# A change to a kernel

A Trainium2 kernel in raw Bass. Each change is traced through the code before it is run; then its result is given, and at the end why.

## The inputs

From the reference program:

~~~python
kernel_name = 'mk_seq_postln_d1_jaxref_r4_0bc02e'
~~~

The reference program's inputs, by name, type and shape:

~~~text
L0_attn_x: float32 [2, 2048, 256]
L0_attn_Wq: float32 [1024, 256]
L0_attn_Wk: float32 [1024, 256]
L0_attn_Wv: float32 [1024, 256]
L0_attn_Wo: float32 [256, 1024]
L0_attn_Wg: float32 [16, 256]
L0_attn_Wb: float32 [16, 256]
L0_attn_cq_w: float32 [1024, 1, 4]
L0_attn_cq_b: float32 [1024]
L0_attn_ck_w: float32 [1024, 1, 4]
L0_attn_ck_b: float32 [1024]
L0_attn_cv_w: float32 [1024, 1, 4]
L0_attn_cv_b: float32 [1024]
L0_ffn_gate_w: float32 [64, 256]
L0_ffn_gate_b: float32 [64]
L0_ffn_w1: float32 [64, 176, 256]
L0_ffn_w2: float32 [64, 256, 176]
L0_ffn_w3: float32 [64, 176, 256]
L0_ffn_ws1: float32 [352, 256]
L0_ffn_ws2: float32 [256, 352]
L0_ffn_ws3: float32 [352, 256]
~~~

## The kernel

This version passes the check below. Parts that the changes do not touch are left out, as marked.

~~~python
from contextlib import ExitStack
import concourse.bass as bass
from concourse import mybir
F32 = mybir.dt.float32
I32 = mybir.dt.int32
U32 = mybir.dt.uint32
ALU = mybir.AluOpType
ACT = mybir.ActivationFunctionType
AX = mybir.AxisListType
NB, T, D = 2, 2048, 256
H, HD = 16, 64
NPAIR = H // 2
NT = T // 128
NTOK = NB * T
NTILE = NB * NT
C = 64
TAPS = 4
E, K, CAP, I = 64, 6, 128, 176
SI = 2 * I
NSLOT = E * CAP
EPS = 1e-5
NEG = -1e30
BIG = 3e38
C_ID, C_INCL, C_SUF, C_MASK, C_STRICT, C_ONES, C_FLAG, C_TOK, C_EBASE, C_OFF, C_EYE, C_LATER, C_END = (
    0, 128, 256, 384, 448, 576, 704, 720, 721, 785, 849, 1105, 1122)
def view(t, offset, *dims, parts=None):
    row = t[:, :].ap[0][0] if len(t.shape) == 2 else t[tuple([slice(None)] * len(t.shape))].ap[0][0]
    first, count = parts or (0, t.shape[0])
    return bass.AP(t, first * row + offset, [[row, count], *[list(d) for d in dims]])
LATENCY = 0.3
ENGINES = ("pe", "dve", "act", "pool", "sp")
COST = {"pe": 0.107, "dve": 0.34, "act": 0.27, "pool": 0.65, "sp": 0.1, "gather": 1.04}
class Queue:
    BEFORE = 2
    def __init__(self, nc, ctx, tag, tiles, split):
        self.split = split
        self.nc, self.ctx, self.tag, self.U = nc, ctx, tag, tiles
        self.lists, self.names, self.sems, self.per = {}, {}, {}, {}
        self.gpsimd_dmas, self.found = set(), None
        self.waits = ctx.enter_context(nc.semaphore(f"{tag}_waits"))
    def sem(self, key):
        if key not in self.sems:
            self.sems[key] = self.ctx.enter_context(self.nc.semaphore(f"{self.tag}_{key}"))
            self.per[key] = 0
        return self.sems[key]
    def before(self, key):
        return 0 if key in self.gpsimd_dmas else self.BEFORE
    def op(self, stream, slot, tile, eng, name, fn, after=(), cost=None, dma=False):
        key = f"{name}{tile % self.U}" if dma else f"{stream}_{eng}"
        self.sem(key)
        if dma and eng == "pool":
            self.gpsimd_dmas.add(key)
        inc = 16 if dma else 1
        self.per[key] += inc
        self.lists.setdefault((stream, slot), []).append(
            (eng, fn, tile, tuple(after), key, inc, cost or COST["gather" if dma and eng == "pool" else eng], name))
        if name:
            self.names[(name, tile % self.U)] = (key, self.per[key], tile)
    def order(self, streams):
        if self.found:
            return self.found
        finished = {}
        free = dict.fromkeys(ENGINES, 0.0)
        for body in range(4):
            order = {eng: [] for eng in ENGINES}
            self.begins = max(free.values())
            lines = {(s, eng): [] for eng in ENGINES for s in streams}
            for slot in range(self.U):
                for s in streams:
                    for x in self.lists.get((s, slot), []):
                        lines[s, x[0]].append(x)
            while any(lines.values()):
                best = None
                for rank, s in enumerate(streams):
                    for eng in ENGINES:
                        if not lines[s, eng]:
                            continue
                        x = lines[s, eng][0]
                        tile = x[2] + body * self.U
                        start = free[eng]
                        for ref in x[3]:
                            name, _, back = ref.partition("-")
                            wanted = tile - int(back or 0)
                            at = self.names[name, wanted % self.U][2]
                            if wanted >= at:
                                start = max(start, finished.get((name, wanted), 1e9))
                        if best is None or (start, rank) < best[:2]:
                            best = (start, rank, s, eng, x)
# ... lines 89 to 94 left out
                if name:
                    finished[name, x[2] + body * self.U] = start + x[6] + (2.5 if x[5] == 16 else LATENCY)
        self.found, self.period = order, max(free.values()) - self.begins
        return order
    def emit(self, eng, handle, streams, c, keep=lambda tile: True):
        waited = {}
        for fn, tile, after, key, inc, *_ in self.order(streams)[eng]:
            if keep(tile):
                needs = {}
                for ref in after:
# ... lines 105 to 113 left out
                    if least > waited.get(sem_key, 0):
                        needs[sem_key] = waited[sem_key] = least
                values = [(sem_key, c.body * self.per[sem_key] + least) for sem_key, least in needs.items()]
                for sem_key, value in values:
                    handle.wait_ge(self.sems[sem_key], value)
# ... lines 119 to 124 left out
class Place:
    def __init__(self, pair, group, groups):
        self.pair, self.group = pair, group
        self.body = pair * groups + group
def gates_phase(nc, a, s):
    sem = s.sem
    with ExitStack() as own:
        gz = own.enter_context(nc.sbuf_tensor("gz", [128, NTILE, 32], F32))
        ga = own.enter_context(nc.sbuf_tensor("ga", [128, NTILE * 32], F32))
        ge = own.enter_context(nc.sbuf_tensor("ge", [128, NTILE * 32], F32))
        wgb = own.enter_context(nc.sbuf_tensor("wgb", [128, 2, 32], F32))
        xs = [own.enter_context(nc.sbuf_tensor(f"xs{i}", [128, 2, 512], F32)) for i in range(2)]
        rows = own.enter_context(nc.sbuf_tensor("rows", [128, 4, 128], F32))
        erows = own.enter_context(nc.sbuf_tensor("erows", [128, 4, 128], F32))
        pz = [own.enter_context(nc.psum_tensor(f"pz{i}", [128, 512], F32)) for i in range(2)]
        pg = own.enter_context(nc.psum_tensor("pg", [128, 512], F32))
        ps = own.enter_context(nc.psum_tensor("ps", [128, 512], F32))
        pr = own.enter_context(nc.psum_tensor("pr", [128, 512], F32))
# ... lines 143 to 148 left out
        def _(sp):
            sp.dma_start(s.const[:, :], a["const"]).then_inc(d_c, 16)
            sp.dma_start(wgb[:, :, :], a["wgb"]).then_inc(d_w, 16)
            with sp.Fori(0, 4) as q:
                for i in range(2):
                    sp.wait_ge(mm, q * 16 + 8 + 8 * i)
                    sp.dma_start(xs[i][:, :, :], a["xt"][:, :, bass.ds((q * 2 + i) * 512, 512)]).then_inc(d_x[i], 16)
            sp.dma_start(s.xt[:, :, :, :], a["xt"].rearrange("p c (b t) -> p c b t", b=NB)).then_inc(d_xt, 16)
            sp.wait_ge(dve, 8)
            sp.wait_ge(act, 4)
            for k in range(4):
                b, j = k // 2, k % 2 * 8
                sp.dma_start(bass.AP(s.gi_rows, j * NPAIR * 512 + b * 256, [[512, 8 * NPAIR], [128, 2], [1, 128]]),
                             rows[:, k, :]).then_inc(out, 16)
                sp.dma_start(bass.AP(s.eg_rows, j * NPAIR * 512 + b * 128, [[512, 8 * NPAIR], [256, 2], [1, 128]]),
                             erows[:, k, :]).then_inc(out, 16)
            sp.wait_ge(out, 128)
            sp.wait_ge(d_xt, 16)
        @block.tensor
        def _(pe):
            pe.wait_ge(d_c, 16)
            pe.wait_ge(d_w, 16)
            pe.sem_inc(mm, 16)
            with pe.Fori(0, 4) as q:
                for i in range(2):
                    pe.wait_ge(d_x[i], q * 16 + 16)
                    pe.wait_ge(ev, q * 2 + 1 + i)
                    for t in range(4):
                        for c in range(2):
                            pe.matmul(pz[i][:, t * 32:t * 32 + 32], xs[i][:, c, t * 128:t * 128 + 128], wgb[:, c, :],
                                      start=(c == 0), stop=(c == 1)).then_inc(mm, 1)
            g = view(gz, 0, (32, NTILE), (1, H))
            pe.wait_ge(dve, 3)
            pe.matmul(pg[:, :], s.const[:, C_INCL:C_INCL + 128], g, start=True, stop=True).then_inc(tr, 1)
            pe.matmul(ps[:, :], s.const[:, C_SUF:C_SUF + 128], g, start=True, stop=True).then_inc(tr, 1)
            pe.wait_ge(dve, 4)
            for k in range(4):
                pe.transpose(pr[:, k * 128:k * 128 + 128], ga[:, k * 128:k * 128 + 128],
                             s.const[:, C_ID:C_ID + 128]).then_inc(tr, 1)
        @block.vector
        def _(ve):
            ve.sem_inc(ev, 2)
            with ve.Fori(0, 4) as q:
                for i in range(2):
                    ve.wait_ge(mm, q * 16 + 24 + 8 * i)
                    ve.tensor_copy(gz[:, bass.ds((q * 2 + i) * 4, 4), :],
                                   pz[i][:, 0:128].rearrange("p (t g) -> p t g", t=4)).then_inc(ev, 1)
            z = view(gz, 0, (1, NTILE * 32))
            ve.wait_ge(ev, 10)
            ve.tensor_scalar(ga[:, :], z, -1.0, None, ALU.mult).then_inc(dve, 1)
            ve.wait_ge(dve, 1)
            ve.tensor_tensor(ga[:, :], ga[:, :], z, ALU.max).then_inc(dve, 1)
            ve.wait_ge(act, 2)
            ve.scalar_tensor_tensor(z, z, 0.0, ge[:, :], ALU.min, ALU.subtract).then_inc(dve, 1)
            ve.wait_ge(tr, 1)
            gi = ga[:, 0:NTILE * H]
            ve.tensor_copy(gi, pg[:, :]).then_inc(dve, 1)
            lb = view(gz, H, (32, NTILE), (1, H))
            ve.wait_ge(dve, 4)
            ve.tensor_tensor(s.cs[:, :, :], lb, view(ga, 0, (H, NTILE), (1, H)), ALU.subtract).then_inc(dve, 1)
            ve.wait_ge(tr, 2)
            ve.tensor_tensor(s.kd[:, :, :], lb, ps[:, :].rearrange("p (t h) -> p t h", h=H), ALU.add).then_inc(dve, 1)
            ve.wait_ge(tr, 6)
            ve.tensor_copy(view(rows, 0, (1, 512)), pr[:, :]).then_inc(dve, 1)
            ve.memset(s.minus_half[:, :], -0.5).then_inc(dve, 1)
        @block.scalar
        def _(ac):
            ac.wait_ge(dve, 2)
            ac.activation(ge[:, :], ga[:, :], ACT.Exp, scale=-1.0).then_inc(act, 1)
            ac.wait_ge(act, 1)
            ac.activation(ge[:, :], ge[:, :], ACT.Ln, bias=1.0).then_inc(act, 1)
            ac.wait_ge(dve, 6)
            ac.activation(s.kd[:, :, :], s.kd[:, :, :], ACT.Exp).then_inc(act, 1)
            ac.wait_ge(dve, 7)
            ac.activation(view(erows, 0, (1, 512)), view(rows, 0, (1, 512)), ACT.Exp).then_inc(act, 1)
class Memory:
    pass
def softless_rstd(op, name, dst, mv, eps, minus_half, after):
    op("pool", f"{name}_eps", lambda e, c: e.tensor_scalar(dst[:, :], mv[:, 1:2], EPS, None, ALU.add), after, .3)
    op("pool", name, lambda e, c: e.tensor_tensor(dst[:, :], dst[:, :], minus_half[:, :], ALU.pow), (f"{name}_eps",), .3)
def loops(nc, own, Q, streams, outer, inner, finish=None):
    block = own.enter_context(nc.Block())
    def program(eng):
        def _(handle):
            with handle.Fori(0, outer) as i:
                with handle.Fori(0, inner) as j:
                    Q.emit(eng, handle, streams, Place(i, j, inner))
            Q.emit(eng, handle, streams, Place(outer, 0, inner), keep=lambda tile: tile < 0)
            if finish:
                finish(eng, handle)
        return _
    for eng, on in (("pe", block.tensor), ("dve", block.vector), ("act", block.scalar),
                    ("pool", block.gpsimd), ("sp", block.sync)):
        on(program(eng))
def stores_done(Q, bodies, *names):
    def finish(eng, handle):
        if eng == "sp":
            for name in names:
                for k in range(Q.U):
                    key = f"{name}{k}"
                    late = Q.per[key] if Q.names[(name, k)][2] < 0 else 0
                    handle.wait_ge(Q.sems[key], (bodies + Q.before(key)) * Q.per[key] + late)
    return finish
def start_queue(nc, Q, fills, more=lambda ve, sem, done: done, loads=()):
    with ExitStack() as own:
        filled = own.enter_context(nc.semaphore(f"{Q.tag}_filled"))
        loaded = own.enter_context(nc.semaphore(f"{Q.tag}_loaded"))
        block = own.enter_context(nc.Block())
        @block.sync
        def _(sp):
            for dst, src in loads:
                sp.dma_start(dst, src).then_inc(loaded, 16)
            if loads:
                sp.wait_ge(loaded, 16 * len(loads))
        @block.vector
        def _(ve):
            for dst, value in fills:
                ve.memset(dst, value).then_inc(filled, 1)
            ve.wait_ge(filled, len(fills))
            ve.wait_ge(filled, more(ve, filled, len(fills)))
            for key, per in Q.per.items():
                if Q.before(key):
                    ve.sem_inc(Q.sems[key], Q.before(key) * per)
U = 8
LAG_K, LAG_B, LAG_C = 1, 6, 7
SUB = 16
BLOCK = SUB * C + SUB
MATRIX = C // SUB * BLOCK
PER_GROUP = 4 * 2 * MATRIX
def half(i):
    return (64 * i, 64)
def delta_phase(nc, a, s):
    with ExitStack() as own:
        def sb(name, cols):
            return own.enter_context(nc.sbuf_tensor(f"delta_{name}", [128, cols], F32))
        def many(name, cols):
            return [sb(f"{name}{i}", cols) for i in range(U)]
        BH = 4 * C
# ... lines 287 to 313 left out
        S = sb("S", NB * C)
        def bank(n, banks=1):
            return own.enter_context(nc.psum_tensor(f"delta_{n}", [128, 512 * banks], F32))
# ... lines 317 to 319 left out
        Q = Queue(nc, own, "dl", U, ("pe", "pool", "sp"))
        ident = s.const[:, C_ID:C_ID + 128]
        QKV = ((1, "k"), (2, "v"), (0, "q"))
        def projected(m):
            return p_b[:, 0:256] if m == 0 else p_a[:, 256 * (m - 1):256 * m]
        for k in range(U):
            def op(eng, name, fn, after=(), cost=None, k=k, **kw):
                Q.op("A", k, k, eng, name, fn, after, cost, **kw)
            last = (f"-{U}",)
            if k == 0:
# ... lines 330 to 366 left out
            for tap in (2, 1, 0):
                for m, n in QKV:
                    ym = view(y, m * 256, (128, NB), (1, 128))
                    to = view(kq[k % 2], 256, (128, NB), (1, 128)) if (n, tap) == ("q", 0) else ym
                    op("dve", f"conv_{n}{tap}", lambda e, c, m=m, tap=tap, ym=ym, to=to: e.scalar_tensor_tensor(
                        to, view(hist, m * 262 + tap, (131, NB), (1, 128)),
                        cw[:, m * 5 + tap:m * 5 + tap + 1], ym, ALU.mult, ALU.add),
                        (f"hist_{n}", f"conv_{n}{tap + 1}") + (("ga1-2", "kqg-2") if (n, tap) == ("q", 0) else ()), .4)
            for m, n in QKV[:2]:
# ... lines 376 to 381 left out
            op("pool", "mask", lambda e, c, k=k: e.tensor_tensor(
                view(rm[k % 2], 0, (C, 4), (1, C)), view(rm[k % 2], 0, (C, 4), (1, C)),
                view(s.const, C_MASK, (0, 4), (1, C)), ALU.add), ("R",))
            op("pool", "arg", lambda e, c, k=k: e.tensor_tensor(
                view(rm[k % 2], 0, (2 * C, NB), (C, 2), (1, C)), view(rm[k % 2], 0, (2 * C, NB), (C, 2), (1, C)),
                view(s.cs, (c.group * U + k) * H + c.pair * 2, (NT * H, NB), (1, 2), (0, C)), ALU.add), ("mask",))
            op("act", "exp", lambda e, c, k=k: e.activation(
                view(ex[k % 2], 1, (C + 1, 4), (1, C)), view(rm[k % 2], 0, (C, 4), (1, C)), ACT.Exp),
# ... lines 390 to 393 left out
        for slot in range(U):
            tile = slot - LAG_K
            k = tile % U
            def op(eng, name, fn, after=(), cost=None, slot=slot, tile=tile, **kw):
                Q.op("K", slot, tile, eng, name, fn, after, cost, **kw)
            op("pool", "sq", lambda e, c, k=k: e.tensor_tensor(sq[:, :], kv[k][:, 0:256], kv[k][:, 0:256], ALU.mult),
               ("kv", "ss-1"))
            op("dve", "ss", lambda e, c: e.tensor_reduce(
                norm2[:, :], sq[:, :].rearrange("p (g d) -> p g d", d=HD), AX.X, ALU.add), ("sq", "rnorm-1"))
            op("pool", "clip", lambda e, c: e.tensor_scalar(norm2[:, :], norm2[:, :], 1e-24, None, ALU.max), ("ss",), .2)
            op("pool", "rnorm", lambda e, c: e.tensor_tensor(
# ... lines 405 to 438 left out
        for slot, tile in ((1, -1), (5, 3)):
            def op(eng, name, fn, after=(), cost=None, slot=slot, tile=tile, **kw):
                Q.op("I", slot, tile, eng, name, fn, after, cost, **kw)
            part = tile % U // 4
            op("sp", "BR", lambda e, c, part=part: e.dma_start(
# ... lines 444 to 460 left out
        for slot in range(U):
            tile = slot - LAG_B
            k = tile % U
            x = xd[k % 2]
            def op(eng, name, fn, after=(), cost=None, slot=slot, tile=tile):
                Q.op("B", slot, tile, eng, name, fn, after, cost)
            t = tile
            last = t // 4 * 4 + 3 - t
# ... lines 469 to 473 left out
            def products(name, dst, lhs, rhs, after):
                for g in range(4):
                    for ch in range(2):
                        op("pe", name if g + ch == 4 else None, lambda e, c, g=g, ch=ch: e.matmul(
                            view(dst, g * C, (1, C), parts=half(ch)), view(lhs[0], lhs[1] + g * C, (1, C), parts=half(ch)),
                            view(rhs[0], rhs[1] + g * C, (1, C), parts=half(ch)), start=True, stop=True), after)
# ... lines 480 to 491 left out
        for slot in range(U):
            tile = slot - LAG_C
            k = tile % U
            def op(eng, name, fn, after=(), cost=None, slot=slot, tile=tile, **kw):
                Q.op("C", slot, tile, eng, name, fn, after, cost, **kw)
            if tile == 0:
                op("dve", "S_start", lambda e, c: e.tensor_scalar(
                    S[:, :], S[:, :], s.const[:, bass.ds(c.group * U + C_FLAG, 1)], None, ALU.mult), ("S1-1",))
            for ch in range(2):
# ... lines 501 to 533 left out
                for b in range(NB):
                    op("dve", f"S{ch}" if b else None, lambda e, c, b=b, ch=ch, k=k: e.scalar_tensor_tensor(
                        view(S, b * C, (1, C)), view(S, b * C, (1, C)),
                        view(eg[k], (b * 2 + ch) * (C + 1) + C, (1, 1)), view(p_ks, 512 + 128 + b * C, (1, C)),
                        ALU.mult, ALU.add), (f"ds{ch}", "EG"))
                for b in range(NB):
                    for h in range(2):
# ... lines 541 to 547 left out
            op("sp", "OUT", lambda e, c, slot=slot, k=k: e.dma_start(
                bass.AP(s.ot, (c.body * U + slot) * 128 * 256, [[256, 128], [1, 256]]), o[k % 2][:, :]),
                ("out",), dma=True)
        def more(ve, sem, done):
            for t in eg:
                ve.memset(view(t, 0, (C + 1, 4), (1, 1)), 1.0).then_inc(sem, 1)
            return done + U
# ... lines 555 to 557 left out
        start_queue(nc, Q, [(t[:, :], 0.0) for t in zeros], more, cleared)
        loops(nc, own, Q, ("C", "I", "A", "B", "K"), NPAIR, NT // U, stores_done(Q, NPAIR * NT // U, "OUT"))
def mix_phase(nc, a, s):
    U = 4
    with ExitStack() as own:
        def sb(name, cols, dt=F32):
            return own.enter_context(nc.sbuf_tensor(f"mix_{name}", [128, cols], dt))
        def two(name, cols, dt=F32):
            return [sb(f"{name}{i}", cols, dt) for i in range(2)]
# ... lines 567 to 576 left out
        slot, tok = two("slot", 8, I32), two("tok", 1, I32)
        tokf = sb("tokf", 1)
        gate, ht = sb("gate", SP3), sb("ht", SP3)
        mhalf = s.minus_half
        def bank(n):
            return own.enter_context(nc.psum_tensor(f"mix_{n}", [128, 512], F32))
        p_y = [bank("p_y0"), bank("p_y1")]
        p_tt, p_g, p_c, p_h1, p_h3, p_z = bank("p_tt"), bank("p_g"), bank("p_c"), bank("p_h1"), bank("p_h3"), bank("p_z")
        Q = Queue(nc, own, "mx", U, ("dve", "pool"))
        ident = s.const[:, C_ID:C_ID + 128]
        for slot_ in range(U):
            k = slot_ % 2
            def op(eng, name, fn, after=(), cost=None, slot_=slot_, **kw):
                Q.op("P", slot_, slot_, eng, name, fn, after, cost, **kw)
            row = lambda c, t=slot_: c.pair * T + (c.group * U + t) * 128
            op("sp", "OT", lambda e, c, k=k, t=slot_: e.dma_start(
# ... lines 593 to 597 left out
            for p in range(NPAIR):
                op("pe", "yproj" if p == NPAIR - 1 else None, lambda e, c, p=p, k=k: e.matmul(
                    p_y[k][:, 0:D], ot[k][:, p * 128:p * 128 + 128], wo[:, p * D:p * D + D],
                    start=(p == 0), stop=(p == NPAIR - 1)), ("OT", "res-2"), .44)
            op("dve", "res", lambda e, c, k=k: e.tensor_tensor(y1[k][:, :], p_y[k][:, 0:D], xr[k][:, :], ALU.add),
               ("yproj", "XR", "x1-2"))
            op("dve", "st", lambda e, c, k=k: e.bn_stats(st[:, :], y1[k][:, :]), ("res",))
            op("dve", "mv", lambda e, c, k=k: e.bn_aggr(mv[k][:, :], st[:, :]), ("st", "x1-2"), .15)
        for slot_ in range(U):
            tile = slot_ - 1
            k = tile % 2
            def op(eng, name, fn, after=(), cost=None, slot_=slot_, tile=tile, **kw):
                Q.op("N", slot_, tile, eng, name, fn, after, cost, **kw)
            softless_rstd(op, "rstd", rstd, mv[k], EPS, mhalf, ("mv", "x1-1"))
            op("dve", "x1", lambda e, c, k=k: e.tensor_scalar(
                x1[k][:, :], y1[k][:, :], mv[k][:, 0:1], rstd[:, 0:1], ALU.subtract, ALU.mult),
                ("rstd", "X1-2", "x1tr-2", "xz-2"))
            op("sp", "X1", lambda e, c, k=k, d=tile: e.dma_start(
                bass.AP(s.x1, (c.body * U + (d + 1)) * 128 * D, [[D, 128], [1, D]]), x1[k][:, :]), ("x1",), dma=True)
            for ch in range(2):
                op("pe", "x1tr" if ch else None, lambda e, c, ch=ch, k=k: e.transpose(
# ... lines 619 to 621 left out
        for slot_ in range(U):
            tile = slot_ - 2
            k = tile % 2
            def op(eng, name, fn, after=(), cost=None, stream="R", slot_=slot_, tile=tile, **kw):
                narrow = stream == "R" and eng == "dve"
                Q.op(stream, slot_, tile, eng, name, fn, after, 0.15 if narrow else cost, **kw)
            for ch in range(2):
                op("pe", "logits" if ch else None, lambda e, c, ch=ch, k=k: e.matmul(
                    p_g[:, 0:E], x1t[k][:, ch * 128:ch * 128 + 128], gw[:, ch * E:ch * E + E],
                    start=(ch == 0), stop=(ch == 1)), ("x1t", "escore-1"))
            op("dve", "negmax", lambda e, c: e.tensor_reduce(negmax[:, :], p_g[:, 0:E], AX.X, ALU.max, negate=True),
               ("logits", "escore-1"))
            op("act", "escore", lambda e, c, k=k: e.activation(
                score[k][:, :], p_g[:, 0:E], ACT.Exp, bias=negmax[:, 0:1], accum_out=expsum[:, 0:1]), ("negmax", "wk-2", "rsum-1"))
            op("dve", "rsum", lambda e, c: e.reciprocal(rsum[:, :], expsum[:, :]), ("escore",))
            op("dve", "score", lambda e, c, k=k: e.tensor_scalar(
                score[k][:, :], score[k][:, :], rsum[:, 0:1], None, ALU.mult), ("rsum",))
            op("dve", "biased", lambda e, c, k=k: e.tensor_tensor(biased[:, 0:E], score[k][:, :], gb[:, :], ALU.add), ("score",))
            op("dve", "m8", lambda e, c: e.max(m8[:, :], biased[:, 0:E]), ("biased",))
            op("dve", "m6", lambda e, c: e.tensor_copy(m6[:, 0:K], m8[:, 0:K]), ("m8",))
            op("dve", "rep", lambda e, c: e.match_replace(rep[:, :], m6[:, :], biased[:, :], -BIG), ("m6",))
            op("dve", "mask", lambda e, c, k=k: e.tensor_tensor(mask[k][:, :], rep[:, 0:E], biased[:, 0:E], ALU.not_equal),
               ("rep", "counts-2", "keep-2"))
            def sop(*args, **kw):
                op(*args, stream="F", **kw)
            for name, wt, dst in (("up1", ws1, p_h1), ("up3", ws3, p_h3)):
                for piece in range(3):
                    for ch in range(2):
                        sop("pe", name if piece * 2 + ch == 5 else None,
                           lambda e, c, wt=wt, dst=dst, piece=piece, ch=ch, k=k: e.matmul(
                               dst[:, piece * 128:piece * 128 + 128],
                               wt[:, ch * SP3 + piece * 128:ch * SP3 + piece * 128 + 128],
                               x1t[k][:, ch * 128:ch * 128 + 128], start=(ch == 0), stop=(ch == 1)),
                           ("x1t", "h-1"))
            sop("act", "tanh", lambda e, c: e.activation(gate[:, :], p_h1[:, 0:SP3], ACT.Tanh, scale=0.5), ("up1", "h-1"))
            sop("dve", "silu", lambda e, c: e.scalar_tensor_tensor(
                gate[:, :], gate[:, :], 1.0, p_h1[:, 0:SP3], ALU.add, ALU.mult), ("tanh",))
            sop("dve", "h", lambda e, c: e.scalar_tensor_tensor(
                ht[:, :], gate[:, :], 0.5, p_h3[:, 0:SP3], ALU.mult, ALU.mult), ("silu", "up3", "down-1"))
            for piece in range(3):
                sop("pe", "down" if piece == 2 else None, lambda e, c, piece=piece: e.matmul(
                    p_z[:, 0:D], ht[:, piece * 128:piece * 128 + 128], ws2[:, piece * D:piece * D + D],
                    start=(piece == 0), stop=(piece == 2)), ("h", "xz-1"), .44)
            sop("dve", "xz", lambda e, c, k=k, d=tile: e.tensor_tensor(
                view(s.xz, (c.body * U + (d + 4)) * D, (1, D)), p_z[:, 0:D], x1[k][:, :], ALU.add), ("down", "x1"))
        for slot_ in range(U):
            tile = slot_ - 3
            k = tile % 2
            def op(eng, name, fn, after=(), cost=None, slot_=slot_, tile=tile, **kw):
                Q.op("S", slot_, tile, eng, name, fn, after, 0.17 if eng == "dve" else cost, **kw)
            op("pe", None, lambda e, c, k=k: e.matmul(p_c[:, 64:128], s.const[:, C_STRICT:C_STRICT + 128], mask[k][:, :],
                                                 start=True, stop=True), ("mask", "cnt-1"))
            op("pe", "counts", lambda e, c, k=k: e.matmul(p_c[:, 128:192], s.const[:, C_ONES:C_ONES + 128], mask[k][:, :],
                                                     start=True, stop=True), ("mask", "cnt-1"))
            if tile == 0:
                op("dve", "cnt_start", lambda e, c: e.tensor_scalar(
                    cnt[:, :], cnt[:, :], s.const[:, bass.ds(c.body + C_FLAG, 1)], None, ALU.mult), ("cnt-1",))
            op("dve", "pos", lambda e, c: e.tensor_tensor(pos[:, :], p_c[:, 64:128], cnt[:, :], ALU.add),
               ("counts", "cnt_start" if tile == 0 else "cnt-1"))
            op("dve", "cnt", lambda e, c: e.tensor_tensor(cnt[:, :], p_c[:, 128:192], cnt[:, :], ALU.add), ("pos",))
            op("dve", "keep", lambda e, c, k=k: e.scalar_tensor_tensor(
                keep[:, :], pos[:, :], float(CAP), mask[k][:, :], ALU.is_lt, ALU.mult), ("cnt",))
            op("dve", "back", lambda e, c: e.tensor_tensor(pos[:, :], s.ebase[:, :], pos[:, :], ALU.subtract), ("keep",))
            op("dve", "val", lambda e, c: e.tensor_tensor(val[:, :], pos[:, :], keep[:, :], ALU.mult), ("back",))
            op("dve", "wk", lambda e, c, k=k: e.tensor_tensor(wk[:, :], score[k][:, :], keep[:, :], ALU.mult), ("val",))
            op("dve", "v8", lambda e, c: e.max(v8[:, :], val[:, :]), ("wk",))
            op("dve", "slot", lambda e, c, k=k: e.tensor_scalar(
                slot[k][:, :], v8[:, :], -1.0, float(NSLOT), ALU.mult, ALU.add), ("v8", "scattered-2"))
            op("dve", "slot_g", lambda e, c, k=k, d=tile: e.tensor_scalar(
                view(s.gslot, (c.body * U + (d + 4)) * 8, (1, 8)), slot[k][:, :], float(NSLOT - 1), float(CAP), ALU.min, ALU.add), ("slot",))
            for i in range(K):
                op("dve", f"w{i}", lambda e, c, i=i: e.scalar_tensor_tensor(
                    junk[:, :], val[:, :], v8[:, i:i + 1], wk[:, :], ALU.is_equal, ALU.mult,
                    accum_out=w6[:, i:i + 1]), ("slot_g",) + ((f"w{i - 1}",) if i else ()))
            op("dve", "w6", lambda e, c, d=tile: e.tensor_copy(
                view(s.gweight, (c.body * U + (d + 4)) * 8, (1, K)), w6[:, 0:K]), (f"w{K - 1}",))
            op("dve", "tok", lambda e, c, k=k: e.tensor_copy(tok[k][:, :], tokf[:, :]), ("scattered-2",))
            op("dve", "tokf", lambda e, c: e.tensor_scalar(tokf[:, :], tokf[:, :], 128.0, None, ALU.add), ("tok",))
            for i in range(K):
                op("pool", "SC", lambda e, c, i=i, k=k: e.indirect_dma_start(
                    out=s.tok.ap(), out_offset=bass.IndirectOffsetOnAxis(ap=slot[k][:, i:i + 1], axis=0),
                    in_=tok[k][:, :], in_offset=None, bounds_check=NSLOT - 1, oob_is_err=False),
                    ("slot", "tok"), dma=True)
            op("sp", "scattered", None, ("SC",))
        def more(ve, sem, done):
            ve.tensor_scalar(tokf[:, :], s.const[:, C_TOK:C_TOK + 1], -384.0, None, ALU.add).then_inc(sem, 1)
            return done + 1
        start_queue(nc, Q, [(t[:, :], 0.0) for t in (*x1t, *x1, *y1, *mv, *score, *mask, wk, val)] + [(cnt[:, :], 1e6), (m6[:, :], -BIG / 2), (biased[:, :], -BIG / 2)],
                    more, [(wo[:, :], a["wo"]), (gw[:, :], a["gw"]), (ws1[:, :], a["ws1"]), (ws3[:, :], a["ws3"]),
                           (ws2[:, :], a["ws2"]),
                           (gb[:, :], bass.AP(a["gb"].tensor, 0, [[0, 128], [1, E]])),
                           (s.tok.ap().rearrange("(p n) o -> p (n o)", p=128), a["zeros"])])
        bodies = NTILE // U
        loops(nc, own, Q, ("N", "S", "R", "F", "P"), NB, NT // U, stores_done(Q, bodies, "X1", "SC"))
def expert_phase(nc, a, s):
    U = 4
    with ExitStack() as own:
        def sb(name, cols, dt=F32):
            return own.enter_context(nc.sbuf_tensor(f"expert_{name}", [128, cols], dt))
        def several(name, cols, dt=F32):
            return [sb(f"{name}{i}", cols, dt) for i in range(U)]
        REST = I - 128
        tokens, by_expert, as_float = sb("tokens", E, I32), sb("by_expert", CAP, I32), sb("as_float", CAP)
        idx, xb, xbt = several("idx", 1, I32), several("xb", D), several("xbt", D)
        w13, w2a, w2b = several("w13", 2 * SI), several("w2a", D), several("w2b", D)
        gate, he, het, yb = several("eg", I), several("he", I), several("het", 256), several("yb", D)
        def bank(n):
            return own.enter_context(nc.psum_tensor(f"expert_{n}", [128, 512], F32))
        p_xt, p_h, p_ht, p_yb = bank("p_xt"), [bank("p_eh0"), bank("p_eh1")], bank("p_ht"), bank("p_yb")
        Q = Queue(nc, own, "ex", U, ("pool",))
        ident = s.const[:, C_ID:C_ID + 128]
        for k in range(U):
            def op(eng, name, fn, after=(), cost=None, k=k, **kw):
                Q.op("X", k, k, eng, name, fn, after, cost, **kw)
            op("sp", "W13", lambda e, c, k=k: e.dma_start(
                w13[k][:, :], a["w13"][bass.ds(c.body * U + k, 1), :, :].rearrange("a p n -> (a p) n")),
               (f"eh-{U}",), dma=True)
            op("sp", "W2", lambda e, c, k=k: e.dma_start(
                w2a[k][:, :], a["w2"][bass.ds(c.body * U + k, 1), 0:128, :].rearrange("a p n -> (a p) n")),
               (f"edown-{U}",), dma=True)
            op("sp", "W2", lambda e, c, k=k: e.dma_start(
                w2b[k][0:REST, :], a["w2"][bass.ds(c.body * U + k, 1), 128:I, :].rearrange("a p n -> (a p) n")),
               (f"edown-{U}",), dma=True)
            op("dve", "idx", lambda e, c, k=k: e.tensor_copy(idx[k][:, :], tokens[:, bass.ds(c.body * U + k, 1)]), (f"xbtr-{U}",))
            op("pool", "XB", lambda e, c, k=k: e.indirect_dma_start(
                out=xb[k][:, :], out_offset=None, in_=s.x1.ap(),
                in_offset=bass.IndirectOffsetOnAxis(ap=idx[k][:, 0:1], axis=0)), ("idx", f"xbtr-{U}"), dma=True)
            for ch in range(2):
                op("pe", "xbtr" if ch else None, lambda e, c, ch=ch, k=k: e.transpose(
                    p_xt[:, ch * 128:ch * 128 + 128], xb[k][:, ch * 128:ch * 128 + 128], ident), ("XB", "xbt-1"))
            op("act", "xbt", lambda e, c, k=k: e.activation(xbt[k][:, :], p_xt[:, 0:D], ACT.Copy), ("xbtr", f"eh-{U}"))
            for ch in range(2):
                op("pe", "eh" if ch else None, lambda e, c, ch=ch, k=k: e.matmul(
                    p_h[k % 2][:, 0:SI], xbt[k][:, ch * 128:ch * 128 + 128], w13[k][:, ch * SI:ch * SI + SI],
                    start=(ch == 0), stop=(ch == 1)), ("xbt", "W13", "ehid-2"), .62)
        for slot in range(U):
            tile = slot - 1
            k = tile % U
            def op(eng, name, fn, after=(), cost=None, slot=slot, tile=tile, **kw):
                Q.op("Y", slot, tile, eng, name, fn, after, cost, **kw)
            op("act", "etanh", lambda e, c, k=k: e.activation(gate[k][:, :], p_h[k % 2][:, 0:I], ACT.Tanh, scale=0.5),
               ("eh", f"ehid-{U}"))
            op("dve", "esilu", lambda e, c, k=k: e.scalar_tensor_tensor(
                gate[k][:, :], gate[k][:, :], 1.0, p_h[k % 2][:, 0:I], ALU.add, ALU.mult), ("etanh",))
            op("dve", "ehid", lambda e, c, k=k: e.scalar_tensor_tensor(
                he[k][:, :], gate[k][:, :], 0.5, p_h[k % 2][:, I:SI], ALU.mult, ALU.mult), ("esilu", f"htr-{U}"))
            op("pe", None, lambda e, c, k=k: e.transpose(p_ht[:, 0:128], he[k][:, 0:128], ident), ("ehid", "het-1"))
            op("pe", "htr", lambda e, c, k=k: e.transpose(p_ht[0:REST, 128:256], he[k][:, 128:I], ident), ("ehid",))
            op("act", None, lambda e, c, k=k: e.activation(het[k][:, 0:128], p_ht[:, 0:128], ACT.Copy), ("htr", f"edown-{U}"))
            op("act", "het", lambda e, c, k=k: e.activation(
                het[k][0:REST, 128:256], p_ht[0:REST, 128:256], ACT.Copy), ("htr",))
            op("pe", None, lambda e, c, k=k: e.matmul(
                p_yb[:, 0:D], het[k][:, 0:128], w2a[k][:, :], start=True, stop=False), ("het", "W2", "yb-1"), .44)
            op("pe", "edown", lambda e, c, k=k: e.matmul(
                p_yb[:, 0:D], het[k][0:REST, 128:256], w2b[k][0:REST, :], start=False, stop=True), (), .44)
            op("dve", "yb", lambda e, c, k=k: e.tensor_copy(yb[k][:, :], p_yb[:, 0:D]), ("edown", f"YB-{U}"))
            op("sp", "YB", lambda e, c, k=k, slot=slot: e.dma_start(
                bass.AP(s.yb, (c.body * U + slot) * CAP * D, [[D, 128], [1, D]]), yb[k][:, :]), ("yb",), dma=True)
        start_queue(nc, Q, [(t[:, :], 0.0) for t in (*gate, *he, *het, *w2a, *w2b, *p_h)],
                    loads=[(by_expert[0:E, :], bass.AP(s.tok, 0, [[CAP, E], [1, CAP]]))])
        turned = own.enter_context(nc.semaphore("ex_turned"))
        with nc.Block() as block:
            @block.vector
            def _(ve):
                ve.tensor_copy(as_float[0:E, :], by_expert[0:E, :]).then_inc(turned, 1)
                ve.wait_ge(turned, 2)
                ve.tensor_scalar(tokens[:, :], p_ht[:, 0:E], 128.0, None, ALU.add).then_inc(turned, 1)
            @block.tensor
            def _(pe):
                pe.wait_ge(turned, 1)
                pe.transpose(p_ht[:, 0:E], as_float[0:E, :], s.const[0:E, C_ID:C_ID + E]).then_inc(turned, 1)
        loops(nc, own, Q, ("Y", "X"), 1, E // U, stores_done(Q, E // U, "YB"))
def combine_phase(nc, a, s, out):
    U = 4
    with ExitStack() as own:
        def sb(name, cols, dt=F32):
            return own.enter_context(nc.sbuf_tensor(f"combine_{name}", [128, cols], dt))
        def several(name, cols, dt=F32):
            return [sb(f"{name}{i}", cols, dt) for i in range(U)]
        idx, wt, g, acc, res = several("cidx", 8, I32), several("cw8", 8), several("g", K * D), several("acc", D), several("res", D)
        st, mv, rstd = sb("cst", 6), sb("cmv", 2), sb("crstd", 1)
        Q = Queue(nc, own, "co", U, ("dve", "pool"))
        for k in range(U):
            def op(eng, name, fn, after=(), cost=None, k=k, **kw):
                Q.op("G", k, k, eng, name, fn, after, cost, **kw)
            op("dve", "idx", lambda e, c, k=k: e.tensor_copy(
                idx[k][:, :], view(s.gslot, (c.body * U + (k + 4)) * 8, (1, 8))), (f"acc{K - 1}-{U}",))
            op("dve", "wt", lambda e, c, k=k: e.tensor_copy(
                wt[k][:, 0:K], view(s.gweight, (c.body * U + (k + 4)) * 8, (1, K))), (f"acc{K - 1}-{U}",))
            for i in range(K):
                op("pool", "G", lambda e, c, i=i, k=k: e.indirect_dma_start(
                    out=g[k][:, i * D:i * D + D], out_offset=None, in_=s.yb.ap(),
                    in_offset=bass.IndirectOffsetOnAxis(ap=idx[k][:, i:i + 1], axis=0)), ("idx", f"acc{K - 1}-{U}"), dma=True)
            op("sp", "gathered", None, ("G",))
        for slot in range(U):
            tile = slot - 1
            k = tile % U
            def op(eng, name, fn, after=(), cost=None, slot=slot, tile=tile, **kw):
                Q.op("S", slot, tile, eng, name, fn, after, cost, **kw)
            for i in range(K):
                op("dve", f"acc{i}", lambda e, c, i=i, k=k, d=tile: e.scalar_tensor_tensor(
                    acc[k][:, :], g[k][:, i * D:i * D + D], wt[k][:, i:i + 1],
                    acc[k][:, :] if i else view(s.xz, (c.body * U + (d + 4)) * D, (1, D)), ALU.mult, ALU.add),
                    ("gathered", f"acc{i - 1}" if i else "wt"))
            op("dve", "st", lambda e, c, k=k: e.bn_stats(st[:, :], acc[k][:, :]), (f"acc{K - 1}",))
            op("dve", "mv", lambda e, c: e.bn_aggr(mv[:, :], st[:, :]), ("st", "rstd-1"))
            softless_rstd(op, "rstd", rstd, mv, EPS, s.minus_half, ("mv", "res-1"))
            op("dve", "res", lambda e, c, k=k: e.tensor_scalar(
                res[k][:, :], acc[k][:, :], mv[:, 0:1], rstd[:, 0:1], ALU.subtract, ALU.mult), ("rstd", f"RES-{U}"))
            op("sp", "RES", lambda e, c, k=k, d=tile: e.dma_start(
                bass.AP(out, (c.body * U + (d + 1)) * 128 * D, [[D, 128], [1, D]]), res[k][:, :]), ("res",), dma=True)
        start_queue(nc, Q, [(t[:, :], 0.0) for t in (*g, *wt)])
        loops(nc, own, Q, ("S", "G"), 1, NTILE // U, stores_done(Q, NTILE // U, "RES"))
def program(nc, a, out):
    with ExitStack() as ctx:
        s = Memory()
        def sb(name, shape, dt=F32):
            return ctx.enter_context(nc.sbuf_tensor(name, shape, dt))
        s.sem = lambda name: ctx.enter_context(nc.semaphore(name))
        s.const = sb("const", [128, C_END])
        s.minus_half = sb("minus_half", [128, 1])
        s.ebase = s.const[:, C_EBASE:C_EBASE + E]
        s.gi_rows = nc.dram_tensor("gi_rows", [NTILE * H, 128], F32, kind="Internal")
        s.eg_rows = nc.dram_tensor("eg_rows", [NTILE * H, 128], F32, kind="Internal")
        s.ot = nc.dram_tensor("ot", [NPAIR * NT + U, 128, NB * 128], F32, kind="Internal")
        s.n_scratch = [nc.dram_tensor(f"n_scratch{i}", [PER_GROUP * 8], F32, kind="Internal") for i in range(2)]
        s.x_scratch = [nc.dram_tensor(f"x_scratch{i}", [PER_GROUP * 8], F32, kind="Internal") for i in range(2)]
        s.x1 = nc.dram_tensor("x1", [128 + NTOK, D], F32, kind="Internal")
        s.tok = nc.dram_tensor("slot_tokens", [NSLOT, 1], I32, kind="Internal")
        s.yb = nc.dram_tensor("slot_rows", [NSLOT + CAP, D], F32, kind="Internal")
        with ExitStack() as attention:
            s.xt = attention.enter_context(nc.sbuf_tensor("xt", [128, 2, NB, T], F32))
            s.cs = attention.enter_context(nc.sbuf_tensor("cs", [128, NTILE, H], F32))
            s.kd = attention.enter_context(nc.sbuf_tensor("kd", [128, NTILE, H], F32))
            gates_phase(nc, a, s)
            delta_phase(nc, a, s)
        s.gslot = sb("gslot", [128, (NTILE + 4) * 8], I32)
        s.gweight = sb("gweight", [128, (NTILE + 4) * 8])
        s.xz = sb("xz", [128, (NTILE + 4) * D])
        mix_phase(nc, a, s)
        expert_phase(nc, a, s)
        combine_phase(nc, a, s, out)
def constants():
    import numpy as np
    c = np.zeros((128, C_END), np.float32)
    i, j = np.indices((128, 128))
    same = i // C == j // C
    c[:, C_ID:C_ID + 128] = i == j
    c[:, C_INCL:C_INCL + 128] = same & (i <= j)
    c[:, C_SUF:C_SUF + 128] = same & (i > j)
    c[:, C_MASK:C_MASK + C] = np.where(i[:, :C] % C <= j[:, :C], 0, NEG)
    c[:, C_STRICT:C_STRICT + 128] = i < j
    c[:, C_ONES:C_ONES + 128] = 1
    c[:, C_FLAG:C_FLAG + 16] = np.arange(16) > 0
    c[:, C_TOK] = np.arange(128)
    c[:, C_OFF:C_OFF + C] = i[:, :C] % C // SUB != j[:, :C] // SUB
    c[:, C_EYE:C_EYE + SUB * SUB] = np.eye(SUB).reshape(-1)
    c[:, C_LATER:C_LATER + 17] = np.arange(17) != 1
    c[:, C_EBASE:C_EBASE + E] = NSLOT - CAP * np.arange(E)
    return c
def kernel(**inputs):
    import numpy as np
    import concourse.bacc as bacc
    from concourse.bass_utils import run_bass_kernel_spmd
    g = {k.removeprefix("L0_"): np.asarray(v) for k, v in inputs.items()}
    f = np.ascontiguousarray
    def in_chunks(m):
        return f(m.T.reshape(2, 128, -1).transpose(1, 0, 2).reshape(128, -1))
    def padded(m, rows):
        return np.concatenate([m, np.zeros((rows - m.shape[0], m.shape[1]), m.dtype)])
    x = g["attn_x"].reshape(NTOK, D)
    qkv = np.stack([g[f"attn_W{n}"].reshape(NPAIR, 128, 2, 128) for n in "qkv"])
    conv = np.stack([np.concatenate([g[f"attn_c{n}_w"][:, 0, :], g[f"attn_c{n}_b"][:, None]], 1)
                     .reshape(NPAIR, 128, TAPS + 1) for n in "qkv"])
    arrays = {
        "const": constants(),
        "x": f(x),
        "xt": f(x.T.reshape(2, 128, NTOK).transpose(1, 0, 2)),
        "wgb": f(np.concatenate([g["attn_Wg"], g["attn_Wb"]]).T.reshape(2, 128, 32).transpose(1, 0, 2)),
        "wqkv": f(qkv.transpose(1, 4, 3, 0, 2).reshape(NPAIR, 128, 2 * 3 * 128)),
        "cw": f(conv.transpose(1, 2, 0, 3).reshape(NPAIR, 128, 3 * (TAPS + 1))),
        "wo": f(g["attn_Wo"].T.reshape(NPAIR, 128, D).transpose(1, 0, 2).reshape(128, NPAIR * D)),
        "gw": in_chunks(g["ffn_gate_w"]),
        "gb": f(g["ffn_gate_b"].reshape(1, E)),
        "ws1": in_chunks(padded(g["ffn_ws1"], 384)),
        "ws3": in_chunks(padded(g["ffn_ws3"], 384)),
        "ws2": f(padded(g["ffn_ws2"].T, 384).reshape(3, 128, D).transpose(1, 0, 2).reshape(128, 3 * D)),
        "w13": f(np.concatenate([g["ffn_w1"], g["ffn_w3"]], 1).transpose(0, 2, 1).reshape(E, 2, 128, SI)
                 .transpose(0, 2, 1, 3).reshape(E, 128, 2 * SI)),
        "w2": f(g["ffn_w2"].transpose(0, 2, 1)),
        "zero_rows": np.zeros((128, PER_GROUP * 8 // 128), np.float32),
        "zeros": np.zeros((128, NSLOT // 128), np.int32),
    }
    nc = bacc.Bacc("TRN2", target_bir_lowering=False, num_devices=1)
    a = {n: nc.dram_tensor(f"in_{n}", v.shape, mybir.dt.from_np(v.dtype), kind="ExternalInput").ap()
         for n, v in arrays.items()}
    out = nc.dram_tensor("out", (128 + NTOK, D), F32, kind="ExternalOutput")
# ... lines 919 to 922 left out
~~~

## The check

Each version is built for the chip and then run in the instruction-level simulator with its race detector on. The run must end, and the outputs must be finite and agree with the reference within bounds. A version can fail by a data race, a semaphore race, a deadlock, NaN or inf, wrong values, a read of memory that it has not written, or a refusal by the build. The simulator fills memory that was never written with NaN and refuses most reads of bytes that still belong to an earlier tile.

## Change 1, to the kernel above

~~~diff
--- before.py
+++ after.py
@@ -18,6 +18,7 @@
 E, K, CAP, I = 64, 6, 128, 176
 SI = 2 * I
 NSLOT = E * CAP
+SLOT_ROW = 2 * CAP
 EPS = 1e-5
 NEG = -1e30
 BIG = 3e38
@@ -688,7 +689,7 @@
             op("dve", "slot", lambda e, c, k=k: e.tensor_scalar(
                 slot[k][:, :], v8[:, :], -1.0, float(NSLOT), ALU.mult, ALU.add), ("v8", "scattered-2"))
             op("dve", "slot_g", lambda e, c, k=k, d=tile: e.tensor_scalar(
-                view(s.gslot, (c.body * U + (d + 4)) * 8, (1, 8)), slot[k][:, :], float(NSLOT - 1), float(CAP), ALU.min, ALU.add), ("slot",))
+                view(s.gslot, (c.body * U + (d + 4)) * 8, (1, 8)), slot[k][:, :], float(NSLOT - 1), float(SLOT_ROW), ALU.min, ALU.add), ("slot",))
             for i in range(K):
                 op("dve", f"w{i}", lambda e, c, i=i: e.scalar_tensor_tensor(
                     junk[:, :], val[:, :], v8[:, i:i + 1], wk[:, :], ALU.is_equal, ALU.mult,
@@ -750,15 +751,15 @@
                 op("pe", "xbtr" if ch else None, lambda e, c, ch=ch, k=k: e.transpose(
                     p_xt[:, ch * 128:ch * 128 + 128], xb[k][:, ch * 128:ch * 128 + 128], ident), ("XB", "xbt-1"))
             op("act", "xbt", lambda e, c, k=k: e.activation(xbt[k][:, :], p_xt[:, 0:D], ACT.Copy), ("xbtr", f"eh-{U}"))
-            for ch in range(2):
-                op("pe", "eh" if ch else None, lambda e, c, ch=ch, k=k: e.matmul(
-                    p_h[k % 2][:, 0:SI], xbt[k][:, ch * 128:ch * 128 + 128], w13[k][:, ch * SI:ch * SI + SI],
-                    start=(ch == 0), stop=(ch == 1)), ("xbt", "W13", "ehid-2"), .62)
         for slot in range(U):
             tile = slot - 1
             k = tile % U
             def op(eng, name, fn, after=(), cost=None, slot=slot, tile=tile, **kw):
                 Q.op("Y", slot, tile, eng, name, fn, after, cost, **kw)
+            for ch in range(2):
+                Q.op("H", slot, tile, "pe", "eh" if ch else None, lambda e, c, ch=ch, k=k: e.matmul(
+                    p_h[k % 2][:, 0:SI], xbt[k][:, ch * 128:ch * 128 + 128], w13[k][:, ch * SI:ch * SI + SI],
+                    start=(ch == 0), stop=(ch == 1)), ("xbt", "W13", "ehid-2"), .62)
             op("act", "etanh", lambda e, c, k=k: e.activation(gate[k][:, :], p_h[k % 2][:, 0:I], ACT.Tanh, scale=0.5),
                ("eh", f"ehid-{U}"))
             op("dve", "esilu", lambda e, c, k=k: e.scalar_tensor_tensor(
@@ -770,6 +771,11 @@
             op("act", None, lambda e, c, k=k: e.activation(het[k][:, 0:128], p_ht[:, 0:128], ACT.Copy), ("htr", f"edown-{U}"))
             op("act", "het", lambda e, c, k=k: e.activation(
                 het[k][0:REST, 128:256], p_ht[0:REST, 128:256], ACT.Copy), ("htr",))
+        for slot in range(U):
+            tile = slot - 2
+            k = tile % U
+            def op(eng, name, fn, after=(), cost=None, slot=slot, tile=tile, **kw):
+                Q.op("Z", slot, tile, eng, name, fn, after, cost, **kw)
             op("pe", None, lambda e, c, k=k: e.matmul(
                 p_yb[:, 0:D], het[k][:, 0:128], w2a[k][:, :], start=True, stop=False), ("het", "W2", "yb-1"), .44)
             op("pe", "edown", lambda e, c, k=k: e.matmul(
@@ -790,7 +796,7 @@
             def _(pe):
                 pe.wait_ge(turned, 1)
                 pe.transpose(p_ht[:, 0:E], as_float[0:E, :], s.const[0:E, C_ID:C_ID + E]).then_inc(turned, 1)
-        loops(nc, own, Q, ("Y", "X"), 1, E // U, stores_done(Q, E // U, "YB"))
+        loops(nc, own, Q, ("H", "Z", "Y", "X"), 1, E // U, stores_done(Q, E // U, "YB"))
 def combine_phase(nc, a, s, out):
     U = 4
     with ExitStack() as own:
@@ -848,7 +854,7 @@
         s.x_scratch = [nc.dram_tensor(f"x_scratch{i}", [PER_GROUP * 8], F32, kind="Internal") for i in range(2)]
         s.x1 = nc.dram_tensor("x1", [128 + NTOK, D], F32, kind="Internal")
         s.tok = nc.dram_tensor("slot_tokens", [NSLOT, 1], I32, kind="Internal")
-        s.yb = nc.dram_tensor("slot_rows", [NSLOT + CAP, D], F32, kind="Internal")
+        s.yb = nc.dram_tensor("slot_rows", [SLOT_ROW + NSLOT, D], F32, kind="Internal")
         with ExitStack() as attention:
             s.xt = attention.enter_context(nc.sbuf_tensor("xt", [128, 2, NB, T], F32))
             s.cs = attention.enter_context(nc.sbuf_tensor("cs", [128, NTILE, H], F32))
~~~

### Trace

1. The hunks, in order.
- `SLOT_ROW = 2 * CAP`: a new constant, 256.
- `slot_g`: the offset added to the gather row in `s.gslot` goes from 128 to 256.
- The two `eh` matmuls leave stream X (tile = k).
- They reappear in a new stream H with `tile = slot - 1`. They read `xbt[k]` and `w13[k]` and write `p_h[k % 2]`, and use the new semaphore key `H_pe`.
- The down matmuls, `yb` and `YB` move to a new stream Z with `tile = slot - 2`. They touch `het[k]`, `w2a[k]`, `w2b[k]`, `p_yb`, `yb[k]` and `s.yb`, with new keys `Z_pe` and `Z_dve`.
- `loops` gets the streams `("H", "Z", "Y", "X")`.
- `s.yb` grows from 8192 + 128 = 8320 rows to 8448.
- The fill list of the expert `start_queue` is not altered.

2. Rows of `s.yb`. `YB` writes at `(c.body * U + slot) * CAP * D`, and block n = 4·body + slot holds global tile n − 2.
- Body 0: slots 0 and 1 are tiles −2 and −1 (blocks 0 and 1), and slot 2 is expert 0, block 2, rows 256..383.
- Body 7, slot 3: block 31, expert 29.
- The tail `Place(outer, 0, inner)` has body = 1·16 + 0 = 16 and keeps tiles < 0. Slots 0 and 1 write blocks 64 and 65, experts 62 and 63.
- The last row is 66·128 − 1 = 8447, inside 8448 rows.

The reader adds 256 to `min(slot, 8191)`, giving rows 256..8447, with expert e at block e + 2. Writer and reader agree, and blocks 0 and 1 are never gathered.

3. The stale tiles in the first body. In the passing code tile −1 of stream Y runs in body 0 on `p_h[1]`, `gate[3]`, `he[3]`, `het[3]`, `w2a[3]` and `w2b[3]`. All of these are in the fill list `(*gate, *he, *het, *w2a, *w2b, *p_h)`. The main loop calls `Q.emit(eng, handle, streams, Place(i, j, inner))` with the default `keep=lambda tile: True`, so negative tiles are emitted in body 0 as well. The question is what the newly negative tiles read there.

4. Stream H, slot 0, body 0: tile −1, k = −1 % 4 = 3. The matmuls read `xbt[3][:, ch * 128:ch * 128 + 128]` and `w13[3][:, ch * SI:ch * SI + SI]`. Each buffer has exactly one writer:
- `xbt[k]` is written by the X op `xbt` (`e.activation(xbt[k][:, :], p_xt[:, 0:D], ACT.Copy)`).
- `w13[k]` is written by the X op `W13` DMA.

For k = 3 both are tile 3 of body 0. Neither buffer is in the fill list, and `loads` holds only `by_expert`.

5. Can tile 3's writes come before tile −1's read?
- `W13` of tile 3 has `after = ("eh-4",)`, which names `eh` of tile −1.
- `xbt` of tile 3 waits on `("xbtr", "eh-4")`, the same op.
- `names[("eh", 3)]` now has tile −1, so in `order` wanted = −1 and at = −1. The test `wanted >= at` holds, and the dependency is on this body's instance.

Both writers therefore come after the read. In the old code `eh` was tile 3 of X, after its own `xbt` and `W13`, so no matmul read those buffers early. Now the first `eh` reads `xbt[3]` and `w13[3]` before this phase has written them.

6. Do the waits of that `eh` block it? Its `after` is `("xbt", "W13", "ehid-2")`, which resolves to tiles −1, −1 and −3. `names[("xbt", 3)]` has tile 3 > −1, so the reference goes to the previous body. `start_queue` covers such references with `ve.sem_inc(Q.sems[key], Q.before(key) * per)`, two bodies' worth. `W133` is an SP DMA key and gets that credit, and so do `X_act` and `Y_dve`. The wait values are computed in the left-out lines of `emit`. On the printed lines the matmul is free to issue at the start of body 0, and with H ranked first it leads the PE order.

7. What those bytes hold. `xbt[3]` and `w13[3]` are new tensors in `expert_phase`, allocated after the tensors of `mix_phase` are released. Their bytes are either never written or still belong to an earlier phase's tensor.
- If they belong to an earlier tensor, the simulator refuses the read at the matmul.
- If they are untouched they are NaN, and the matmul reads memory that nothing has written.

The expert tensors per partition are `w13` 4·704·4 = 11264 bytes, plus five sets of 4·256·4 = 4096 (`xb`, `xbt`, `w2a`, `w2b`, `het`) and smaller ones. `xbt[3]` lies about 8 KiB into the phase's area and `w13[3]` about 18 to 20 KiB. The mix tensors include `wo` (8·256·4 = 8192 bytes) and `ws1`, `ws3`, `ws2` (768·4 = 3072 each), with `ot`, `y1` and `x1` beside them, and the delta phase had its own buffers before that. An overlap with earlier tensors is thus the likely case, although the addresses are not printed.

8. Stream Z in body 0. Tile −2 (k = 2) reads `het[2]`, `w2a[2]` and `w2b[2][0:REST]`; tile −1 reads the k = 3 buffers. All are zeroed by the fill list. `W2` of tile 2 waits on `edown-4`, tile −2, so the load follows the read. `het[2]` is rewritten by Y tile 2 after `("htr", "edown-4")`. These reads are covered.

9. `p_yb` and `yb[k]`. The first down matmul waits on `yb-1`, with `start=True`. `edown` has no `after` but follows it in the same `(Z, pe)` line. The Trainium skill, "TensorE: Matmul & The Clock Gate", states that matmuls start and end in program order, so the pair accumulates correctly. `yb` waits on `("edown", "YB-4")`, which orders the reuse of `yb[k]`.

10. `p_h` banks. `eh` of tile t waits on `ehid` of t − 2, the last reader of the same bank, and `etanh` waits on `eh` of its own tile. In the tail, H tile −1 at body 16 is expert 63, with `xbt[3]` and `w13[3]` written in body 15. That read is sound.

11. Cycles and final waits. Every backward reference (among them `eh-4`, `edown-4`, `ehid-2`, `yb-1`, `YB-4`) points to an earlier tile, and no op depends on a later one. In `stores_done`, keys `YB2` and `YB3` have negative tiles, so they wait for (16 + 2)·16 + 16 = 304, and `YB0` and `YB1` wait for 288. These match 16 increments in the loop plus the tail's. No new SBUF or PSUM space is taken, and the operands of the moved ops are unchanged.

12. Weighing. The row offsets, Z's stale tiles, the bank waits and the closing counts all close. The remaining fault holds on every schedule: the first `eh` matmul, tile −1 of body 0, reads `xbt[3]` and `w13[3]`, which no fill, load or earlier op of this phase writes, and whose writers wait for it. The forecast is a refused read of memory not written under those names, met at the first PE instruction of the expert loop. A NaN finding or a pass are the less likely outcomes.

Verdict before the run: it reads memory that it has not written, or goes out of bounds (chance of passing: 9 in 100).

### Result

The version read memory that it had not written, or went out of bounds.

~~~text
RuntimeError: Attempt to read data for sbuf tensor expert_xbt3 (id: 169) accessed memory that's potentially conflicting with
  - mix_gw (line 565, 
~~~

## Trying a fix

Step 4 found this: `expert_xbt3` is `xbt[3]`, read by `eh` of tile −1, and the named holder `mix_gw` confirms step 7's stale-bytes branch. The message is cut after that name. `w13[3]` has the same slip. The fill list must initialise both.

~~~diff
--- before.py
+++ after.py
@@ -784,5 +784,5 @@
             op("sp", "YB", lambda e, c, k=k, slot=slot: e.dma_start(
                 bass.AP(s.yb, (c.body * U + slot) * CAP * D, [[D, 128], [1, D]]), yb[k][:, :]), ("yb",), dma=True)
-        start_queue(nc, Q, [(t[:, :], 0.0) for t in (*gate, *he, *het, *w2a, *w2b, *p_h)],
+        start_queue(nc, Q, [(t[:, :], 0.0) for t in (*gate, *he, *het, *w2a, *w2b, *xbt, *w13, *p_h)],
                     loads=[(by_expert[0:E, :], bass.AP(s.tok, 0, [[CAP, E], [1, CAP]]))])
         turned = own.enter_context(nc.semaphore("ex_turned"))
~~~

The memsets finish before the loop block starts, so tile −1 multiplies zeros, and its results go to the unread block 1. The fills grow from 22 to 30; `len(fills)` follows, and no space is added. The writers of `xbt[3]` and `w13[3]` still wait for `eh-4`. The remaining risk is a wait value in the left-out lines of `emit` or a race among the moved streams, which the first refusal could have hidden. Chance of passing: 88 in 100.

The patched version passed the check.

The run confirms that the refused read is gone and that no second fault lay behind it in the simulator; the patched version was not run on a chip. For the check the patch cures the fault: tile −1 now reads bytes that this phase has written. It orders nothing in the loop and keeps the whole change. Only the k = 3 buffers need the fill. The run did not test `w13` apart from `xbt`.

## Why change 1 failed

The deciding rule is the check's: most reads of bytes that still belong to an earlier tile are refused, this matmul's included, even when the result is never used. Before the change `eh` had tile k, so it ran after its own `xbt` and `W13` in each body, and neither buffer needed a fill.

By the code a chip's output would be unharmed (not run): the stale product ends in block 1 of `s.yb`, rows 128..255, while gathers start at row 256, and the next `eh` in that bank has `start=True`.

On a chip. Only the checker objects to this; by the code and the pages no harm to the result on a chip follows (not run).

The trace in hindsight. Steps 4 and 5 decided it. Step 7, "five sets", omits `yb`, which makes a sixth set of 4096 bytes. Step 6 rested on the left-out lines of `emit`, step 7 on unprinted addresses. Step 6, "it leads the PE order", and step 12, "the first PE instruction of the expert loop", are not established: `order` compares `(start, rank)`, start time first, and keeps the order of the last of its four simulated bodies, so the rank of H alone does not put `eh` first. The patched version passed, which agrees with steps 8 to 11 that the rest of the change closes.

To carry over. When an op of a software-pipelined loop is moved to a later lag so that it runs on negative tiles in the first body, list every buffer it reads on those tiles and check that something has written each by then, whether a start-up fill, a load or an earlier op of the phase, since the usual writer may not yet have run.
